# A change to a kernel

A Trainium2 kernel in raw Bass. Each change is traced through the code before it is run; then its result is given, and at the end why.

## The inputs

From the reference program:

~~~python
kernel_name = 'mk_adaln_d1_jaxref_r8_8c77eb'
~~~

The reference program's inputs, by name, type and shape:

~~~text
L0_attn_x: float32 [4, 512, 128]
L0_attn_Wd_q_w: float32 [128, 64]
L0_attn_Wd_q_b: float32 [64]
L0_attn_Wu_q_w: float32 [64, 128]
L0_attn_Wu_q_b: float32 [128]
L0_attn_Wq_r_w: float32 [64, 128]
L0_attn_Wq_r_b: float32 [128]
L0_attn_Wk_r_w: float32 [128, 128]
L0_attn_Wk_r_b: float32 [128]
L0_attn_Wd_kv_w: float32 [128, 64]
L0_attn_Wd_kv_b: float32 [64]
L0_attn_Wu_k_w: float32 [64, 128]
L0_attn_Wu_k_b: float32 [128]
L0_attn_Wu_v_w: float32 [64, 128]
L0_attn_Wu_v_b: float32 [128]
L0_attn_Wo_w: float32 [128, 128]
L0_attn_Wo_b: float32 [128]
L0_ffn_Wqkv: float32 [6, 128, 3072]
L0_ffn_q_scale: float32 [6, 64]
L0_ffn_k_scale: float32 [6, 64]
L0_ffn_Wo: float32 [6, 1024, 128]
L0_ffn_ln_g: float32 [6, 128]
L0_ffn_ln_b: float32 [6, 128]
L0_ffn_W1: float32 [6, 128, 682]
L0_ffn_b1: float32 [6, 682]
L0_ffn_W2: float32 [6, 341, 128]
L0_ffn_b2: float32 [6, 128]
L0_c: float32 [4, 128]
L0_wmod: float32 [128, 768]
~~~

## The kernel

This version passes the check below. Parts that the changes do not touch are left out, as marked.

~~~python
import itertools
from contextlib import ExitStack
import numpy as np
import concourse.bass as bass
from concourse import mybir
F32 = mybir.dt.float32
F32R = mybir.dt.float32r
BF16 = mybir.dt.bfloat16
ALU = mybir.AluOpType
ACT = mybir.ActivationFunctionType
AX_X = mybir.AxisListType.X
AX_XY = mybir.AxisListType.XY
P = 128
B, T, D = 4, 512, 128
TT = T // P
AH, AD = 16, 8
AQ = 64
AG = 4
NG = AH // AG
DEPTH, H, DH, WIN = 6, 16, 64, 32
INNER = H * DH
HP = H // 2
NWIN = T // WIN
# ... lines 24 to 26 left out
EPS = 1e-5
NEG = -1e30
# ... lines 29 to 35 stand in the diff
UT = 2 * MU
LT = 2 * B * UT
LB = 2 * B * TT
NT = DEPTH * LT
NB = DEPTH * LB
LAG = GT + 4
BATCH = 2 * TT
VEC = {}
for _n in ("bq_c", "bq_r", "bq_s", "bk_c", "bk_r", "bk_s", "b_o", "b_dq", "b_dkv"):
    VEC[_n] = len(VEC)
for _i in range(DEPTH):
    for _n in ("qs", "ks", "g", "b", "b2"):
# ... lines 48 to 54 left out
        self.engine, self.passed = engine, {}
    def wait_ge(self, sem, value):
        if value > self.passed.get(sem.name, 0):
            self.passed[sem.name] = value
            self.engine.wait_ge(sem, value)
class Ring:
# ... lines 61 to 72 left out
    def bank(self, *step):
        return self.banks[self.turn[step] % len(self.banks)]
    def fills(self, *step):
        return self.filled
    def empties(self, *step):
        return self.emptied[self.by[step]]
    def full(self, *step):
        return self.filled, self.turn[step] + 1
    def empty(self, *step):
        return self.empties(*step), self.nth[step]
# ... lines 83 to 103 left out
    "rT": dict(tensor=12.5, scalar=12.7),
}
def order_a(engine):
    timed = []
    def put(place, *step):
        if engine in PLACES_A[step[0]]:
            timed.append((place + PLACES_A[step[0]][engine], len(timed), step))
    for b in range(B):
        for kind in ("xT", "norm", "hT", "v", "oT", "proj", "norm2", "rT"):
# ... lines 113 to 131 left out
    return [("mod",)] * (engine in ("tensor", "vector", "scalar")) + [step for _, _, step in sorted(timed)]
def tile(n):
    i, n = divmod(n, LT)
    k, j = divmod(n, UT)
    return i, k // 2, k % 2, j // MU, (k % 2) * MU + j % MU
def where(n):
    i, n = divmod(n, LB)
    k, t = divmod(n, TT)
    return i, k // 2, k % 2, t
FIRST = tuple((0, kind, half) for kind, half in ((0, 0), (1, 0), (0, 1), (1, 1), ("v", 0), ("v", 1), ("w1", 0),
# ... lines 142 to 147 stand in the diff
    "square_sums": dict(tensor=0.1, scalar=0.4),
    "norms": dict(tensor=0.5, vector=0.7, scalar=0.85),
    "norm_parts": dict(gpsimd=0.85),
# ... lines 151 to 156 stand in the diff
    "move": dict(sync=0.8),
    "fetch": dict(sync=1.25),
    "values": dict(tensor=0.55, scalar=0.8, gpsimd=0.45, sync=0.9),
    "apply": dict(tensor=1.8, scalar=1.95),
    "product": dict(tensor=2.6, vector=2.95),
    "shifted": dict(scalar=3.25),
# ... lines 163 to 169 stand in the diff
    "write_out": dict(tensor=8.15, vector=7.9, scalar=8.35, sync=8.85),
}
def order_b(engine):
    timed = []
    def put(place, *step):
        timed.append((place + PLACES.get(step[0], {}).get(engine, 0.0), len(timed), step))
    for k, w in enumerate(FIRST):
# ... lines 177 to 181 left out
    put(-0.9, "load_w2", 0)
    for f in range(DEPTH * B):
# ... lines 184 to 199 stand in the diff
        for kind in ("shifted", "token_major", "statistics", "scaled", "feature_major", "down"):
            put(place, kind, f)
# ... lines 202 to 204 left out
        if f >= (DEPTH - 1) * B:
            put(place, "write_out", f - (DEPTH - 1) * B)
    for i in range(1, DEPTH):
        place = i * LB + START
        for half in range(2):
            late = (1 - half) * (TT - 1)
# ... lines 211 to 221 left out
def build(nc, a, scratch, out):
    ctx = ExitStack()
    sem = lambda name: ctx.enter_context(nc.semaphore(name))
    def sb(scope, name, shape, dt=F32):
        return scope.enter_context(nc.sbuf_tensor(name, shape, dt))
    psum = ctx.enter_context(nc.psum_tensor("psum", [P, 8, 512], F32))
    bank = lambda i: psum[:, i, :]
# ... lines 229 to 234 left out
    rT = sb(ctx, "rT", [P, B, T])
# ... lines 236 to 243 left out
    vec = lambda key, n=P: vecs[0:n, VEC[key]:VEC[key] + 1]
# ... lines 245 to 276 left out
    oG = wmod[:, 0:T]
    rden = sb(sa, "rden", [P, TT, AG])
# ... lines 279 to 285 stand in the diff
    wqk_hi = sb(ctx, "wqk_hi", [P, 2, 2, WCH], F32R)
    wqk_lo = sb(ctx, "wqk_lo", [P, 2, 2, WCH], F32R)
    wv_hi = sb(ctx, "wv_hi", [P, 2, WCH], F32R)
    wv_lo = sb(ctx, "wv_lo", [P, 2, WCH], F32R)
    wo = sb(ctx, "wo", [P, HP, D])
    w1_hi = sb(ctx, "w1_hi", [P, 2 * DI], F32R)
    w1_lo = sb(ctx, "w1_lo", [P, 2 * DI], F32R)
# ... lines 293 to 311 stand in the diff
    sdiff = sb(ctx, "sdiff", [P, HU, 2 * WIN])
    px = sb(ctx, "px", [P, 2, HU, WIN])
    pt = sb(ctx, "pt", [P, 2, HU, WIN])
    pxT = sb(ctx, "pxT", [P, 2, 2, HU, WIN])
    rd = sb(ctx, "rd", [P, HU])
    onT = sb(ctx, "onT", [P, MU, P])
    hn_hi = sb(ctx, "hn_hi", [P, T], F32R)
    hn_lo = sb(ctx, "hn_lo", [P, T], F32R)
    hid = sb(ctx, "hid", [P, NC, T])
    xs = hid[:, 1, :]
    hn = hid[:, 0, :]
# ... lines 323 to 329 left out
    for step in itertools.chain(plan_a["tensor"], plan_a["vector"], plan_a["scalar"]):
        nth_a.setdefault(step, sum(s[0] == step[0] for s in nth_a) + 1)
    for step in plan_a["tensor"]:
        if step[0] not in ("exps", "weighted"):
            bank_a.fill(*step)
    for step in plan_a["scalar"]:
        if step[0] in ("xT", "hT", "ct", "oT", "norm2", "rT"):
            bank_a.drain("act", *step)
    for step in plan_a["vector"]:
        if step[0] in ("mod", "rope", "v", "pack", "maxima", "peaks", "divide", "proj"):
# ... lines 340 to 359 left out
        kind, b = norms_a[k]
# ... lines 361 to 365 left out
    bank_n = ring("n", (2, 3))
    for step in plan["tensor"]:
        if step[0] in ("values", "apply", "token_major", "feature_major", "gate", "write_out", "product", "up", "down"):
            bank_b.fill(*step)
        if step[0] in ("square_sums", "norms", "norm_rows", "scale"):
            bank_n.fill(*step)
    for step in plan["scalar"]:
        if step[0] in ("values", "apply", "token_major", "feature_major", "gate", "write_out"):
            bank_b.drain("act", *step)
        if step[0] in ("square_sums", "norm_rows"):
            bank_n.drain("act", *step)
    for step in plan["vector"]:
        if step[0] in ("product", "up", "down"):
            bank_b.drain("dve", *step)
        if step[0] in ("norms", "scale"):
            bank_n.drain("dve", *step)
    loads = list(FIRST[:2]) + [step[1:] for step in plan["sync"] if step[0] == "load"]
    splits = [step[1:] for step in plan["gpsimd"] if step[0] == "split"]
    s_cb = sem("s_constants_b_loaded")
    s_wraw = [sem("s_wraw0_loaded"), sem("s_wraw1_loaded")]
    s_wo = [sem("s_wo0_loaded"), sem("s_wo1_loaded")]
    s_w2 = sem("s_w2_loaded")
# ... lines 388 to 400 stand in the diff
    s_v0 = [sem("s_v0_even"), sem("s_v0_odd")]
    s_rd = sem("s_rd")
    s_xs = sem("s_xs")
    s_statsb, s_mvb, s_var, s_rstdb, s_nmr, s_xnb = (sem(f"s_{n}_b") for n in ("stats", "mv", "var", "rstd", "nmr", "xn"))
    s_hn, s_hhi, s_hlo = sem("s_hn"), sem("s_hn_hi"), sem("s_hn_lo")
# ... lines 406 to 418 left out
        return s_v0[n % 2], 16 * sum(1 if m % TT == 0 else 2 for m in range(n % 2, n + 1, 2))
    def last_heads(i, which, half):
# ... lines 421 to 428 stand in the diff
            for t in range(TT):
                m = engine.transpose(into[:, t * P:(t + 1) * P], src(t), ident[:, :])
# ... lines 431 to 436 left out
        for step in plan_a["tensor"]:
# ... lines 438 to 491 left out
            elif kind == "exps":
# ... lines 493 to 496 left out
                for c in range(2):
                    t0 = (2 * half + c) * P
# ... lines 499 to 501 left out
            elif kind == "weighted":
# ... lines 503 to 506 left out
                for hh in range(AG):
                    m = engine.matmul(bank(6)[32 * hh:32 * hh + 32, :], vtok[:, b % 2, 2 * half + c, g * AG + hh, :],
                                      pT[:, half, hh, c, :], start=half == 0 and c == 0, stop=half == 1 and c == 1,
                                      skip_group_check=True)
# ... lines 511 to 529 left out
            elif kind == "rT":
# ... lines 531 to 534 left out
        pe.wait_ge(s_cb, 64)
        for step in plan["tensor"]:
            kind, *k = step
            if step in bank_b.turn:
                bk, fills = bank_b.bank(*step), bank_b.fills(*step)
            if kind == "heads":
                n, = k
                i, b, half, which, m_ = tile(n)
# ... lines 543 to 549 stand in the diff
                g, = k
                pe.wait_ge(s_sq, GT * (g + 1))
                pe.wait_ge(*bank_n.free(*step))
                for j in range(GT):
                    m = engine.matmul(bank_n.bank(*step)[SC * j:SC * (j + 1), :], pairsel[:, :], sq[:, (GT * g + j) % NSQ, :],
                                      start=True, stop=True)
                m.then_inc(bank_n.fills(*step), 1)
            elif kind == "norms":
                g, = k
                into = bank_n.bank(*step)
                pe.wait_ge(*bank_n.empty("square_sums", g))
                pe.wait_ge(*bank_n.free(*step))
                transpose_tiles(into, lambda t: nsq[:, t * P:(t + 1) * P]).then_inc(bank_n.fills(*step), 1)
            elif kind == "norm_rows":
                g, = k
                into = bank_n.bank(*step)
                pe.wait_ge(s_parts, g + 1)
                pe.wait_ge(*bank_n.free(*step))
                for t in range(TT):
                    m = engine.transpose(into[:, t * P:(t + 1) * P], rn2[:, t, :], ident[:, :])
# ... lines 570 to 594 stand in the diff
                i, b, half, t = where(n)
                pe.wait_ge(*split_done(i, "v", half))
                pe.wait_ge(*bank_b.free(*step))
                mm3(bk, [p_[:, b % 2, WIN + t * P:WIN + (t + 1) * P] for p_ in (xs_hi, xs_lo)],
                    [w_[:, half, :] for w_ in (wv_hi, wv_lo)]).then_inc(fills, 1)
            elif kind == "apply":
# ... lines 601 to 604 left out
                pe.wait_ge(*bank_b.empty("values", n))
                pe.wait_ge(*bank_b.free(*step))
                for j in range(MU):
# ... lines 608 to 614 stand in the diff
                n, = k
                i, b, half, t = where(n)
                pe.wait_ge(*bank_b.empty("apply", n))
                pe.wait_ge(s_wo[half], 16 * (i + 1))
                pe.wait_ge(*bank_b.free(*step))
                for j in range(MU):
                    m = engine.matmul(bk[:, 0:P], wo[:, half * MU + j, :], onT[:, j, :], start=j == 0, stop=j == MU - 1)
# ... lines 622 to 655 left out
    halves = ((slice(0, 64), 0), (slice(64, P), 1))
    mod_made = (s_mod, 8)
    def swapped_in(n):
        return s_swap[n // 2 % 2], 32 * (n // 4 + 1)
    def vector(engine):
# ... lines 661 to 670 left out
        for step in plan_a["vector"]:
            kind, *k = step
            if bank_a.turn.get(step) is not None:
                bk, empties = bank_a.bank(*step), bank_a.empties(*step)
# ... lines 675 to 752 left out
            elif kind == "divide":
# ... lines 754 to 764 left out
                engine.tensor_tensor(otok[:, :, g * AG:g * AG + AG, :], o[:, :, :, 0:AD], den, ALU.mult).then_inc(empties, 1)
            elif kind == "proj":
# ... lines 767 to 770 left out
                engine.tensor_scalar(yT[:, :], bk, vec("b_o"), mod[:, 2, b:b + 1], ALU.add, ALU.mult).then_inc(empties, 1)
                dve.wait_ge(*bank_a.empty("xT", b))
                dve.wait_ge(*bank_a.empty(*step))
                engine.tensor_tensor(xT[:, b, :], xT[:, b, :], yT[:, :], ALU.add).then_inc(s_x1, 1)
            elif kind == "norm2":
# ... lines 776 to 782 stand in the diff
            if step in bank_b.turn:
                bk, empties = bank_b.bank(*step), bank_b.empties(*step)
            if kind == "split":
                if splits.index(step[1:]) < NFIRST:
                    hi_, lo_ = w_parts[k[1]](k[2])
                    w_ = w_raw[:, loads.index(step[1:]) % 2, 0:hi_.shape[1]]
                    dve.wait_ge(*raw_loaded(*k))
# ... lines 790 to 812 stand in the diff
                dve.wait_ge(s_parts, g)
                dve.wait_ge(*bank_n.full(*step))
                engine.tensor_scalar(rn_x.rearrange("p (t k r) -> p t k r", t=TT, r=2), x_, 1e-24, None,
# ... lines 816 to 835 stand in the diff
                mb = smax[:, :].rearrange("p (k o) -> p k o", o=1).broadcast_to([P, HU, 2 * WIN])
                dve.wait_ge(s_scb, n + 1)
# ... lines 838 to 840 left out
                engine.tensor_tensor(sdiff[:, :, :], sv, mb, ALU.subtract).then_inc(s_sdiff, 1)
            elif kind == "sums":
                n, = k
                dve.wait_ge(s_px, n + 1)
                engine.tensor_reduce(rd[:, :], px[:, :, :, :].rearrange("p b k j -> p k b j"), AX_XY, ALU.add).then_inc(s_sum, 1)
# ... lines 846 to 854 left out
            elif kind == "product":
                n, = k
                i, b, half, t = where(n)
                r_ = rT[:, b, t * P:(t + 1) * P].rearrange("p (w s q) -> p w s q", w=2, s=2)
                if half:
                    dve.wait_ge(*bank_b.empty("product", n - TT))
                dve.wait_ge(*bank_b.full(*step))
                engine.tensor_tensor(r_, bk[:, 0:P].rearrange("p (s w q) -> p w s q", w=2, s=2), r_,
                                     ALU.add).then_inc(empties, 1)
            elif kind == "statistics":
# ... lines 865 to 868 left out
                    engine.bn_stats(stats[:, t, :], xn[:, t, :]).then_inc(s_statsb, 1)
# ... lines 870 to 879 stand in the diff
                dve.wait_ge(s_hlo, f + 1)
# ... lines 881 to 884 left out
                engine.scalar_tensor_tensor(out=hid[0:n, c, :], in0=bk[0:n, :], scalar=vec(("b1a", f // B, c), n),
                                            in1=hid[0:n, c, :], op0=ALU.add, op1=ALU.mult).then_inc(empties, 1)
            elif kind == "down":
                f, = k
                dve.wait_ge(*bank_b.full(*step))
                engine.scalar_tensor_tensor(out=rT[:, f % B, :], in0=bk, scalar=vec(("b2", f // B)), in1=rT[:, f % B, :],
                                            op0=ALU.add, op1=ALU.add).then_inc(empties, 1)
# ... lines 892 to 896 left out
    def scalar(engine):
# ... lines 898 to 902 left out
        for step in plan_a["scalar"]:
            kind, *k = step
            if bank_a.turn.get(step) is not None:
                bk, empties = bank_a.bank(*step), bank_a.empties(*step)
# ... lines 907 to 921 left out
            elif kind == "hT":
# ... lines 923 to 927 left out
                engine.activation(hT[:, :], bk, ACT.Identity, bias=mod[:, 0, b:b + 1],
                                  scale=mod[:, 1, b:b + 1]).then_inc(empties, 1)
# ... lines 930 to 942 left out
            elif kind == "exps":
# ... lines 944 to 947 left out
                engine.activation(pT[:, half, hh, :, :], psum[:, 2 * (e % 2):2 * (e % 2) + 2, :], ACT.Exp,
                                  scale=1.0 / float(np.sqrt(np.float32(AH + AQ + AQ)))).then_inc(s_exp, 1)
# ... lines 950 to 955 left out
            elif kind == "oT":
                act.wait_ge(*bank_a.full(*step))
                engine.copy(oT[:, :], bk).then_inc(empties, 1)
            elif kind == "rT":
# ... lines 960 to 962 left out
                engine.activation(rT[:, b, :], bk, ACT.Identity, bias=mod[:, 3, b:b + 1],
                                  scale=mod[:, 4, b:b + 1]).then_inc(empties, 1)
        act.wait_ge(*end_a)
        load_exp_ln()
        for step in plan["scalar"]:
            kind, *k = step
            if step in bank_b.turn:
# ... lines 970 to 976 stand in the diff
                    act.wait_ge(*bank_b.empty("down", f - B))
                for rows, late in halves:
# ... lines 979 to 989 stand in the diff
            elif kind == "square_sums":
                g, = k
                if g:
                    act.wait_ge(*bank_n.full("norms", g - 1))
                act.wait_ge(*bank_n.full(*step))
                engine.copy(nsq[:, :], bank_n.bank(*step)).then_inc(bank_n.empties(*step), 1)
            elif kind == "norms":
                g, = k
                act.wait_ge(*bank_n.empty(*step))
                engine.activation(rn_y, rn_x, ACT.Ln).then_inc(s_ln, 1)
                act.wait_ge(s_ln, g + 1)
# ... lines 1001 to 1025 stand in the diff
                    act.wait_ge(*bank_b.full("apply", n - 2))
                act.wait_ge(*bank_b.full(*step))
                engine.copy(v1[:, n % 2, :, :], bk.rearrange("p (h d) -> p h d", d=DH)).then_inc(empties, 1)
            elif kind == "apply":
                n, = k
                if n:
                    act.wait_ge(*bank_b.full("product", n - 1))
                act.wait_ge(*bank_b.full(*step))
# ... lines 1034 to 1040 stand in the diff
                engine.copy(xs[64:P, 0:1], zeroc[64:P, :])
                for rows, late in halves:
                    engine.copy(xs[rows, late:], rT[rows, f % B, 0:T - late]).then_inc(s_xs, 1)
            elif kind == "token_major":
                f, = k
                if f:
                    act.wait_ge(*bank_b.full("feature_major", f - 1))
                act.wait_ge(s_out, 16 * (f - (DEPTH - 1) * B))
                act.wait_ge(*bank_b.full(*step))
                engine.copy(xn_all, bk).then_inc(empties, 1)
            elif kind == "scaled":
                f, = k
                act.wait_ge(s_nmr, 2 * f + 2)
                for t in range(TT):
                    m = engine.activation(xn[:, t, :], xn[:, t, :], ACT.Identity, bias=shiftn[:, t:t + 1],
                                          scale=rstd[:, t:t + 1])
# ... lines 1057 to 1082 left out
    def gpsimd(engine):
# ... lines 1084 to 1090 left out
        for step in plan_a["gpsimd"]:
            kind, *k = step
            if kind == "pack":
# ... lines 1094 to 1102 left out
                for hh in range(AG):
                    rows = slice(32 * hh, 32 * hh + 32)
# ... lines 1105 to 1107 left out
            elif kind in ("norm", "norm2"):
# ... lines 1109 to 1119 left out
                engine.tensor_tensor(shiftn[:, :], mv[:, :, 0], rstd[:, :], ALU.mult).then_inc(s_rstd, 1)
                pool.wait_ge(s_rstd, 4 * n + 3)
                engine.tensor_scalar(shiftn[:, :], shiftn[:, :], -1.0, None, ALU.mult).then_inc(s_rstd, 1)
# ... lines 1123 to 1125 left out
                        engine.memset(k3[:, par, :, :, :].bitcast(F32), 0.0).then_inc(s_fill, 1)
        pool.wait_ge(*end_a)
# ... lines 1128 to 1141 stand in the diff
                if splits.index(step[1:]) >= NFIRST:
                    i, w, half = k
                    hi_, lo_ = w_parts[w](half)
                    w_ = w_raw[:, loads.index(step[1:]) % 2, 0:hi_.shape[1]]
                    pool.wait_ge(*raw_loaded(*k))
                    if w == "v":
                        pool.wait_ge(*bank_b.full("values", last_unit(i - 1, half)))
                    elif w == "w1":
                        pool.wait_ge(*bank_b.full("up", i * B - 1, NC - 1))
                    else:
                        pool.wait_ge(s_heads, last_heads(i - 1, w, half) + 1)
                    engine.tensor_copy(hi_, w_).then_inc(s_split_p, 1)
                    pool.wait_ge(*split_begun(*k))
                    engine.tensor_tensor(lo_, w_, hi_.bitcast(F32), ALU.subtract).then_inc(s_split_p, 1)
            elif kind == "sums":
                n, = k
# ... lines 1158 to 1190 stand in the diff
                    if n >= 2:
                        pool.wait_ge(*bank_b.full("apply", n - 2))
                    engine.memset(v0[0:WIN, n % 2, :, :], 0.0).then_inc(s_v0z, 1)
            elif kind == "statistics":
                f, = k
                pool.wait_ge(s_mvb, TT * (f + 1))
                engine.tensor_scalar(rstd[:, :], mv[:, :, 1], EPS, None, ALU.add).then_inc(s_var, 1)
# ... lines 1198 to 1200 left out
                engine.tensor_tensor(shiftn[:, :], mv[:, :, 0], rstd[:, :], ALU.mult).then_inc(s_nmr, 1)
                pool.wait_ge(s_nmr, 2 * f + 1)
                engine.tensor_scalar(shiftn[:, :], shiftn[:, :], -1.0, None, ALU.mult).then_inc(s_nmr, 1)
    def sync(engine):
        sp = Once(engine)
# ... lines 1206 to 1224 left out
        engine.dma_start(bv[:, :], a["bv"].rearrange("(o n) -> o n", o=1).broadcast_to([P, D])).then_inc(s_a, 16)
# ... lines 1226 to 1228 left out
        engine.dma_start(onesc[:, :], a["onesc"]).then_inc(s_a, 16)
        engine.dma_start(lam[:, :], a["lam"]).then_inc(s_a, 16)
# ... lines 1231 to 1240 stand in the diff
                load(*k)
            elif kind == "load_wo":
                i, half = k
                if i:
                    sp.wait_ge(*bank_b.full("product", last_unit(i - 1, half)))
                engine.dma_start(wo[:, half * HP // 2:(half + 1) * HP // 2, :],
                                 a["wo"][i, half * WCH:(half + 1) * WCH].rearrange("(m p) d -> p m d", p=P)
                                 ).then_inc(s_wo[half], 16)
            elif kind == "load_w2":
                i, = k
                if i:
                    sp.wait_ge(*bank_b.full("down", i * B - 1))
                for c, (c0, n) in enumerate(DI_CHUNKS):
# ... lines 1254 to 1264 stand in the diff
                    sp.wait_ge(s_pxT[n % 2], 32 * (n // 2))
                sp.wait_ge(s_pt, n + 1)
                engine.dma_start(scratch[n % 2], pt[:, :, :, :].rearrange("p b k q -> p (b k q)")).then_inc(s_moved[n % 2], 16)
            elif kind == "fetch":
                n, = k
                if n:
                    sp.wait_ge(*bank_b.full("apply", n - 1))
                else:
                    sp.wait_ge(s_fill_d, 2)
                sp.wait_ge(s_moved[n % 2], 16 * (n // 2 + 1))
                for w_ in range(2):
# ... lines 1276 to 1278 left out
            elif kind == "values":
                n, = k
                now, last = v1[:, n % 2, :, :], v1[:, 1 - n % 2, :, :]
# ... lines 1282 to 1300 left out
def constants():
# ... lines 1302 to 1321 left out
    c.update(selg=selg, onesc=onesc, lam=lam)
    half = np.arange(0, DH, 2, dtype=f)
    inv_freq = (f(1.0) / f(10000.0) ** (half / f(DH))).astype(f)
    t = np.arange(T, dtype=f)
    fr = (t[:, None] * inv_freq[None, :]).astype(f)
    fr = np.concatenate([fr, fr], -1)
    base = ((half + f(0.4 * DH)) / f(1.4 * DH)).astype(f)
    power = ((t - T // 2) / f(WIN // 2)).astype(f)
    sc = (base[None, :] ** power[:, None]).astype(f)
    sc = np.concatenate([sc, sc], -1)
# ... lines 1332 to 1339 stand in the diff
    c["pairsel"] = pairsel
    selr = np.zeros((P, 4, P), f)
    for k in range(4):
        for hp in range(2):
            for part in range(2):
                selr[8 * part + 2 * k + hp, k, 64 * hp:64 * hp + 64] = 1
# ... lines 1346 to 1355 stand in the diff
    from concourse.bass_utils import run_bass_kernel_spmd
    x = {k.replace("L0_", ""): np.ascontiguousarray(v) for k, v in inputs.items()}
    pair = np.arange(D).reshape(-1, 2)[:, ::-1].reshape(-1)
    turn = np.arange(DH).reshape(2, -1).T.reshape(-1)
    wqkv = x["ffn_Wqkv"].reshape(DEPTH, D, 3 * H, DH)
    wqkv = np.concatenate([wqkv[:, :, :2 * H][..., turn], wqkv[:, :, 2 * H:]], axis=2).reshape(DEPTH, D, 3 * INNER)
    arrays = constants()
    vecs = np.zeros((P, NVEC), np.float32)
    def put(key, v):
        vecs[0:len(v), VEC[key]] = v
# ... lines 1366 to 1399 left out
~~~

## The check

Each version is built for the chip and then run in the instruction-level simulator with its race detector on. The run must end, and the outputs must be finite and agree with the reference within bounds. A version can fail by a data race, a semaphore race, a deadlock, NaN or inf, wrong values, a read of memory that it has not written, or a refusal by the build. The simulator fills memory that was never written with NaN and refuses most reads of bytes that still belong to an earlier tile.

## Change 1, to the kernel above

~~~diff
--- before.py
+++ after.py
@@ -29,7 +29,8 @@
 EXP_LN = 6
 GT = 4
 WCH = INNER // 2
-NRAW, NSWAP, NSQ = 4, 4, 4
+NROT, NSWAP, NSQ = 4, 4, 4
+NRQ = 4
 SC = 32
 HU = H // 2
 MU = HU // 2
@@ -142,6 +143,7 @@
                                                  ("w1", 1)))
 START, UP = 7.6, 0.0
 PLACES = {
+    "shift_parts": dict(gpsimd=0.0),
     "heads": dict(tensor=-0.2, vector=0.35, scalar=0.0),
     "swap": dict(sync=0.65),
     "rotate": dict(gpsimd=1.9),
@@ -151,6 +153,7 @@
     "norm_rows": dict(tensor=1.1, scalar=1.45),
     "scale": dict(tensor=3.7, vector=4.0),
     "mask": dict(scalar=-0.45),
+    "weigh": dict(gpsimd=0.3),
     "scores": dict(tensor=-0.25, vector=0.2, scalar=0.35),
     "sums": dict(vector=0.55, gpsimd=0.7),
     "blocks": dict(vector=1.0),
@@ -163,7 +166,7 @@
     "token_major": dict(tensor=3.65, scalar=3.75),
     "statistics": dict(vector=4.1, gpsimd=4.05),
     "scaled": dict(scalar=4.9),
-    "feature_major": dict(tensor=5.2, vector=5.75, scalar=5.5),
+    "feature_major": dict(tensor=5.2, gpsimd=5.75, scalar=5.5),
     "gate": dict(tensor=5.9, scalar=6.15),
     "up": dict(tensor=6.45, vector=6.35),
     "down": dict(tensor=6.7, vector=7.2),
@@ -184,16 +187,17 @@
         put(f * UT - 0.6 if f else -0.8, "shift_parts", f)
     for n in range(NT):
         put(n / 2, "heads", n)
-        put(n / 2, "scale", n)
+        if tile(n)[3]:
+            put(n / 2, "scale", n)
     for n in range(0, NT, 2):
         put(n / 2 + 0.5, "swap", n)
         put(n / 2 + 0.5, "rotate", n)
         put(n / 2 + 0.5, "rotate", n + 1)
     for g in range(NT // GT):
-        for kind in ("square_sums", "norms", "norm_parts", "norm_rows"):
+        for kind in ("square_sums", "norms", "norm_parts") + ("norm_rows",) * (g % 2):
             put(GT * (g + 1) / 2 - 0.5, kind, g)
     for n in range(NB):
-        for kind in ("mask", "scores", "sums", "blocks", "move", "fetch", "values", "apply", "product"):
+        for kind in ("mask", "scores", "weigh", "sums", "blocks", "move", "fetch", "values", "apply", "product"):
             put(n + START, kind, n)
     for f in range(DEPTH * B):
         place = (f + 1) * BATCH + START - 1
@@ -279,7 +283,7 @@
     oT = sb(sa, "oT", [P, T])
     yT = sb(sa, "yT", [P, T])
     sa.close()
-    masks = sb(ctx, "masks", [P, 2, 512], BF16)
+    masks = sb(ctx, "masks", [P, 2, 2 * WIN])
     tabs = sb(ctx, "tabs", [P, 4, T])
     pairsel = sb(ctx, "pairsel", [P, SC])
     w_raw = sb(ctx, "w_raw", [P, 2, WCH])
@@ -293,19 +297,20 @@
     w2 = sb(ctx, "w2", [P, NC, D])
     xs_hi = sb(ctx, "xs_hi", [P, 2, WIN + T], F32R)
     xs_lo = sb(ctx, "xs_lo", [P, 2, WIN + T], F32R)
-    raw = sb(ctx, "raw", [P, NRAW, T])
+    turned = sb(ctx, "turned", [P, NROT, 2, T])
     swapped = sb(ctx, "swapped", [P, NSWAP, T])
     sq = sb(ctx, "sq", [P, NSQ, T])
-    u = sb(ctx, "u", [P, 2 * GT, T])
+    u = sb(ctx, "u", [P, GT, T])
     nsq = sb(ctx, "nsq", [P, T])
     mhalf = sb(ctx, "mhalf", [P, TT])
     rq = sb(ctx, "rq", [P, 3, TT * 2 * GT])
     rn2 = sb(ctx, "rn2", [P, TT, P])
     rn_x, rn_y, rn_t = (rq[:, j, :] for j in range(3))
+    rqs = sb(ctx, "rqs", [P, NRQ, TT, HU])
     rnT = sb(ctx, "rnT", [P, 2, T], F32R)
     selr = sb(ctx, "selr", [P, GT, P], F32R)
-    qz = sb(ctx, "qz", [P, HP, NWIN, 2, WIN])
-    kT = sb(ctx, "kT", [P, HP, WIN + T])
+    qT = sb(ctx, "qT", [P, HP, T])
+    kz = sb(ctx, "kz", [P, HP, 2, WIN + T])
     v1 = sb(ctx, "v1", [P, 2, HU, DH])
     v0 = sb(ctx, "v0", [P, 2, HU, DH])
     smax = sb(ctx, "smax", [P, HU])
@@ -388,13 +393,14 @@
     s_fill_p, s_fill_d = sem("s_fills_pool"), sem("s_fills_dve")
     s_split_d, s_split_p = sem("s_split_dve"), sem("s_split_pool")
     s_xhi, s_xlo = sem("s_xs_hi"), sem("s_xs_lo")
-    s_heads, s_raw, s_sq, s_cos = sem("s_heads"), sem("s_raw"), sem("s_sq"), sem("s_cos")
+    s_heads, s_sq, s_turned = sem("s_heads"), sem("s_sq"), sem("s_turned")
     s_swap = [sem(f"s_swap{k}") for k in range(NSWAP // 2)]
-    s_sin, s_rot = sem("s_sin"), sem("s_rotated")
+    s_rot = sem("s_rotated")
     s_ln, s_y0 = sem("s_ln"), sem("s_rnorm_guess")
     s_newton, s_parts = sem("s_rnorm_op"), sem("s_rn_parts")
     s_mask = sem("s_mask")
     s_scb, s_smax, s_sdiff, s_px = sem("s_scores"), sem("s_smax"), sem("s_sdiff"), sem("s_px")
+    s_weigh = sem("s_weighed")
     s_sum, s_pn, s_pt = sem("s_prob_sums"), sem("s_pn"), sem("s_pt")
     s_moved, s_pxT = ([sem(f"s_{n}_{k}") for k in ("even", "odd")] for n in ("moved", "pxT"))
     s_v0z = sem("s_v0_zeros")
@@ -421,8 +427,10 @@
         return i * LT + (B - 1) * 2 * UT + half * UT + which * MU + MU - 1
     def last_unit(i, half):
         return i * LB + (B - 1) * BATCH + half * TT + TT - 1
-    def scaled_tile(n, j):
-        return (n // TT) * UT + MU + j
+    def query_tile(n, j):
+        return (n // TT) * UT + j
+    def newton(g):
+        return g // 2 * 8 + g % 2 * 3
     def tensor(engine):
         pe = Once(engine)
         def transpose_tiles(into, src):
@@ -543,7 +551,7 @@
                 cols = slice((m_ % MU) * P, (m_ % MU + 1) * P)
                 pe.wait_ge(s_xlo, 2 * (i * B + b + 1))
                 pe.wait_ge(*split_done(i, which, half))
-                pe.wait_ge(s_cos, n - 1)
+                pe.wait_ge(s_turned, n - 1)
                 mm3(bank(n % 2), (wqk_hi[:, which, half, cols], wqk_lo[:, which, half, cols]),
                     (xs_hi[:, b % 2, WIN:], xs_lo[:, b % 2, WIN:])).then_inc(s_heads, 1)
             elif kind == "square_sums":
@@ -570,25 +578,24 @@
                 m.then_inc(bank_n.fills(*step), 1)
             elif kind == "scale":
                 n, = k
-                pe.wait_ge(s_fill_p, 5)
+                pe.wait_ge(s_fill_p, 4)
                 pe.wait_ge(*bank_n.empty("norm_rows", n // GT))
                 pe.wait_ge(*bank_n.free(*step))
-                engine.matmul(bank_n.bank(*step), selr[:, n % GT, :], rnT[:, (n // GT) % 2, :], start=True,
+                engine.matmul(bank_n.bank(*step), selr[:, n % GT, :], rnT[:, n // UT % 2, :], start=True,
                               stop=True).then_inc(bank_n.fills(*step), 1)
             elif kind == "scores":
                 n, = k
                 _, _, half, t = where(n)
                 pe.wait_ge(s_mask, n + 1)
                 for j in range(MU):
-                    pe.wait_ge(*bank_n.empty("scale", scaled_tile(n, j)))
-                    for s_ in range(2):
-                        for w_ in range(2):
-                            win, m_ = 4 * t + 2 * w_ + s_, half * MU + j
-                            last = j == MU - 1 and s_ == 1 and w_ == 1
-                            m = engine.matmul(bank(4)[64 * w_:64 * w_ + 64, (j * 2 + s_) * 64:][:, 0:64],
-                                              qz[:, m_, win, :, :].rearrange("p h q -> p (h q)"),
-                                              kT[:, m_, win * WIN:(win + 2) * WIN], start=False, stop=last,
-                                              skip_group_check=True)
+                    m_ = half * MU + j
+                    pe.wait_ge(s_rot, query_tile(n, j) + 1)
+                    pe.wait_ge(*bank_n.empty("scale", query_tile(n, j) + MU))
+                    for w_ in range(4):
+                        t0 = (4 * t + w_) * WIN
+                        m = engine.matmul(bank(4)[WIN * w_:WIN * (w_ + 1), j * P:(j + 1) * P], qT[:, m_, t0:t0 + WIN],
+                                          kz[:, m_, :, t0:t0 + 2 * WIN], start=False, stop=j == MU - 1 and w_ == 3,
+                                          skip_group_check=True)
                 m.then_inc(s_scb, 1)
             elif kind == "values":
                 n, = k
@@ -608,7 +615,7 @@
                     for s_ in range(2):
                         for hp in range(2):
                             m = engine.matmul(bk[64 * hp:64 * hp + 64, (2 * j + s_) * 64:(2 * j + s_) * 64 + 64],
-                                              (v1 if s_ else v0)[:, n % 2, 2 * j + hp, :], pxT[:, hp, :, 2 * j + s_, :],
+                                              (v1 if s_ else v0)[:, n % 2, 2 * j + hp, :], pxT[:, s_, :, 2 * j + hp, :],
                                               start=True, stop=True)
                 m.then_inc(fills, 1)
             elif kind == "product":
@@ -776,7 +783,7 @@
                 dve.wait_ge(*bank_a.full(*step))
                 moments(step, lambda t: bk[:, t * P:(t + 1) * P])
         dve.wait_ge(*end_a)
-        engine.memset(qz[:, :, :, :, :], 0.0).then_inc(s_fill_d, 1)
+        engine.memset(kz[:, :, :, :], 0.0).then_inc(s_fill_d, 1)
         engine.memset(pxT[:, :, :, :, :], 0.0).then_inc(s_fill_d, 1)
         for step in plan["vector"]:
             kind, *k = step
@@ -790,23 +797,17 @@
                     engine.tensor_copy(hi_, w_).then_inc(s_split_d, 1)
                     dve.wait_ge(*split_begun(*k))
                     engine.tensor_tensor(lo_, w_, hi_.bitcast(F32), ALU.subtract).then_inc(s_split_d, 1)
-            elif kind == "shift_parts":
-                f, = k
-                for j, (rows, late) in enumerate(halves):
-                    hi_, lo_ = (w_[rows, f % 2, WIN + late:] for w_ in (xs_hi, xs_lo))
-                    dve.wait_ge(s_xhi, 2 * f + j + 1)
-                    engine.tensor_tensor(lo_, rT[rows, f % B, 0:T - late], hi_.bitcast(F32), ALU.subtract).then_inc(s_xlo, 1)
             elif kind == "heads":
                 n, = k
                 i, _, _, which, _ = tile(n)
-                slot = n % (2 * GT)
+                both = bank(n % 2).rearrange("p (o q) -> p o q", o=1).broadcast_to([P, 2, T])
                 dve.wait_ge(s_cb, 64)
-                dve.wait_ge(s_fill_p, 6)
-                if n >= 2 * GT:
-                    dve.wait_ge(*bank_n.empty("scale", n - 2 * GT))
+                dve.wait_ge(s_fill_p, 4)
+                dve.wait_ge(s_rot, n - NROT + 1)
                 dve.wait_ge(s_sq, n + 1)
-                engine.scalar_tensor_tensor(out=u[:, slot, :], in0=bank(n % 2), scalar=vec(("ks" if which else "qs", i)),
-                                            in1=tabs[:, 2 * which, :], op0=ALU.mult, op1=ALU.mult).then_inc(s_cos, 1)
+                engine.scalar_tensor_tensor(out=turned[:, n % NROT, :, :], in0=both, scalar=vec(("ks" if which else "qs", i)),
+                                            in1=tabs[:, 2 * which:2 * which + 2, :], op0=ALU.mult,
+                                            op1=ALU.mult).then_inc(s_turned, 1)
             elif kind == "norms":
                 g, = k
                 x_ = bank_n.bank(*step).rearrange("p (t k r) -> p t k r", t=TT, r=SC)[:, :, :, 0:2]
@@ -816,20 +817,16 @@
                                      ALU.max).then_inc(bank_n.empties(*step), 1)
             elif kind == "scale":
                 n, = k
-                _, _, half, which, m_ = tile(n)
-                slot, nb, r_ = n % (2 * GT), bank_n.bank(*step), n // (2 * UT)
+                _, _, half, _, m_ = tile(n)
+                nb, r_ = bank_n.bank(*step), n // (2 * UT)
                 dve.wait_ge(s_fill_d, 1)
                 dve.wait_ge(s_rot, n + 1)
                 dve.wait_ge(s_scb, (r_ - 1) * BATCH + half * TT + TT)
                 dve.wait_ge(*bank_n.full(*step))
-                if which == 0:
-                    for hp in range(2):
-                        s_ = slice(64 * hp, 64 * hp + 64)
-                        m = engine.tensor_tensor(qz[s_, m_, :, hp, :], u[s_, slot, :].rearrange("p (w q) -> p w q", q=WIN),
-                                                 nb[s_, :].rearrange("p (w q) -> p w q", q=WIN), ALU.mult)
-                    m.then_inc(bank_n.empties(*step), 1)
-                else:
-                    engine.tensor_tensor(kT[:, m_, WIN:], u[:, slot, :], nb, ALU.mult).then_inc(bank_n.empties(*step), 1)
+                for hp in range(2):
+                    s_ = slice(64 * hp, 64 * hp + 64)
+                    m = engine.tensor_tensor(kz[s_, m_, hp, WIN:], u[s_, n % GT, :], nb[s_, :], ALU.mult)
+                m.then_inc(bank_n.empties(*step), 1)
             elif kind == "scores":
                 n, = k
                 sv = bank(4).rearrange("p (k j) -> p k j", j=2 * WIN)
@@ -870,10 +867,6 @@
                 dve.wait_ge(s_statsb, TT * (f + 1))
                 for t in range(TT):
                     engine.bn_aggr(mv[:, t, :], stats[:, t, :]).then_inc(s_mvb, 1)
-            elif kind == "feature_major":
-                f, = k
-                dve.wait_ge(s_hhi, f + 1)
-                engine.tensor_tensor(hn_lo[:, :], hn, hn_hi[:, :].bitcast(F32), ALU.subtract).then_inc(s_hlo, 1)
             elif kind == "up":
                 f, c = k
                 n = DI_CHUNKS[c][1]
@@ -970,7 +963,7 @@
                 bk, empties = bank_b.bank(*step), bank_b.empties(*step)
             if kind == "shift_parts":
                 f, = k
-                act.wait_ge(s_fill_p, 4)
+                act.wait_ge(s_fill_p, 3)
                 if f >= 2:
                     act.wait_ge(*bank_b.full("values", (f - 2) * BATCH + BATCH - 1))
                 if f >= B:
@@ -979,11 +972,7 @@
                     engine.copy(xs_hi[rows, f % 2, WIN + late:], rT[rows, f % B, 0:T - late]).then_inc(s_xhi, 1)
             elif kind == "heads":
                 n, = k
-                i, _, _, which, _ = tile(n)
-                if n >= NRAW:
-                    act.wait_ge(*swapped_in(n - NRAW))
                 act.wait_ge(s_heads, n + 1)
-                engine.mul(raw[:, n % NRAW, :], bank(n % 2), vec(("ks" if which else "qs", i))).then_inc(s_raw, 1)
                 if n >= NSQ:
                     act.wait_ge(*bank_n.full("square_sums", (n - NSQ) // GT))
                 engine.activation(sq[:, n % NSQ, :], bank(n % 2), ACT.Square).then_inc(s_sq, 1)
@@ -1001,25 +990,25 @@
                 engine.activation(rn_y, rn_y, ACT.Exp, scale=-0.5).then_inc(s_y0, 1)
             elif kind == "norm_rows":
                 g, = k
-                if g >= 2:
-                    act.wait_ge(*bank_n.full("scale", (g - 2) * GT + GT - 1))
+                if g >= 4:
+                    act.wait_ge(*bank_n.full("scale", (g - 4) * GT + GT - 1))
                 act.wait_ge(*bank_n.full(*step))
-                engine.copy(rnT[:, g % 2, :], bank_n.bank(*step)).then_inc(bank_n.empties(*step), 1)
+                engine.copy(rnT[:, g // 2 % 2, :], bank_n.bank(*step)).then_inc(bank_n.empties(*step), 1)
             elif kind == "mask":
                 n, = k
-                act.wait_ge(s_fill_p, 6)
+                mask = masks[:, 1 if n % TT == 0 else 0, :].rearrange("p (o j) -> p o j", o=1).broadcast_to([P, HU, 2 * WIN])
+                act.wait_ge(s_cb, 64)
                 act.wait_ge(s_sdiff, n)
-                engine.copy(bank(4), masks[:, 1 if n % TT == 0 else 0, :]).then_inc(s_mask, 1)
+                engine.copy(bank(4).rearrange("p (k j) -> p k j", j=2 * WIN), mask).then_inc(s_mask, 1)
             elif kind == "scores":
                 n, = k
                 act.wait_ge(s_pt, n)
-                act.wait_ge(s_sdiff, n + 1)
+                act.wait_ge(s_weigh, n + 1)
                 engine.activation(px[:, :, :, :].rearrange("p b k j -> p k b j"),
                                   sdiff[:, :, :].rearrange("p k (j b) -> p k b j", b=2), ACT.Exp,
                                   scale=8.0).then_inc(s_px, 1)
             elif kind == "values":
                 n, = k
-                act.wait_ge(s_fill_p, 7)
                 if n:
                     act.wait_ge(*v0_loaded(n - 1))
                 if n >= 2:
@@ -1034,7 +1023,7 @@
                 engine.copy(onT[:, :, :].rearrange("p k c -> p (k c)"), bk).then_inc(empties, 1)
             elif kind == "shifted":
                 f, = k
-                act.wait_ge(s_fill_p, 4)
+                act.wait_ge(s_fill_p, 1)
                 if f:
                     act.wait_ge(*bank_b.full("down", f - 1))
                 act.wait_ge(*bank_b.empty("product", f * BATCH + BATCH - 1))
@@ -1128,14 +1117,12 @@
         engine.memset(zeroc[:, :], 0.0).then_inc(s_fill_p, 1)
         engine.memset(xs_hi[:, :, 0:WIN + 1].bitcast(F32), 0.0).then_inc(s_fill_p, 1)
         engine.memset(xs_lo[:, :, 0:WIN + 1].bitcast(F32), 0.0).then_inc(s_fill_p, 1)
-        engine.memset(kT[:, :, 0:WIN], 0.0).then_inc(s_fill_p, 1)
         pool.wait_ge(s_const, 32)
         pool.wait_ge(s_cb, 64)
-        engine.tensor_copy(selr[:, :, :].rearrange("k g p -> k (g p)"), u[:, 0, :]).then_inc(s_fill_p, 1)
-        engine.tensor_copy(masks[:, :, :], u[:, 1:3, :]).then_inc(s_fill_p, 1)
+        engine.tensor_copy(selr[:, :, :].rearrange("k g p -> k (g p)"), turned[:, 0, 0, :]).then_inc(s_fill_p, 1)
         engine.memset(mhalf[:, :], -0.5).then_inc(s_fill_p, 1)
         engine.memset(rn2[:, :, :], 0.0).then_inc(s_fill_p, 1)
-        pool.wait_ge(s_fill_p, 8)
+        pool.wait_ge(s_fill_p, 6)
         for step in plan["gpsimd"]:
             kind, *k = step
             if kind == "split":
@@ -1158,33 +1145,57 @@
                 pool.wait_ge(s_rd, n + 1)
                 r_ = rd[:, :].rearrange("p (b k j) -> p b k j", b=1, j=1).broadcast_to([P, 2, HU, WIN])
                 engine.tensor_tensor(px[:, :, :, :], px[:, :, :, :], r_, ALU.mult).then_inc(s_pn, 1)
+            elif kind == "shift_parts":
+                f, = k
+                for j, (rows, late) in enumerate(halves):
+                    hi_, lo_ = (w_[rows, f % 2, WIN + late:] for w_ in (xs_hi, xs_lo))
+                    pool.wait_ge(s_xhi, 2 * f + j + 1)
+                    engine.tensor_tensor(lo_, rT[rows, f % B, 0:T - late], hi_.bitcast(F32), ALU.subtract).then_inc(s_xlo, 1)
+            elif kind == "feature_major":
+                f, = k
+                pool.wait_ge(s_hhi, f + 1)
+                engine.tensor_tensor(hn_lo[:, :], hn, hn_hi[:, :].bitcast(F32), ALU.subtract).then_inc(s_hlo, 1)
+            elif kind == "weigh":
+                n, = k
+                r_ = rqs[:, n // TT % NRQ, n % TT, :].rearrange("p (k o) -> p k o", o=1).broadcast_to([P, HU, 2 * WIN])
+                pool.wait_ge(s_parts, 2 * (n // TT) + 1)
+                pool.wait_ge(s_sdiff, n + 1)
+                engine.tensor_tensor(sdiff[:, :, :], sdiff[:, :, :], r_, ALU.mult).then_inc(s_weigh, 1)
             elif kind == "rotate":
                 n, = k
-                which, slot, s_ = tile(n)[3], n % (2 * GT), n % NSWAP
+                _, _, half, which, m_ = tile(n)
                 pool.wait_ge(*swapped_in(n))
-                engine.tensor_tensor(swapped[:, s_, :], swapped[:, s_, :], tabs[:, 2 * which + 1, :],
-                                     ALU.mult).then_inc(s_sin, 1)
-                pool.wait_ge(s_sin, n + 1)
-                pool.wait_ge(s_cos, n + 1)
-                engine.tensor_tensor(u[:, slot, :], u[:, slot, :], swapped[:, s_, :], ALU.add).then_inc(s_rot, 1)
+                pool.wait_ge(s_turned, n + 1)
+                if which:
+                    if n >= UT:
+                        pool.wait_ge(*bank_n.empty("scale", n - UT))
+                else:
+                    pool.wait_ge(s_scb, (n // (2 * UT) - 1) * BATCH + half * TT + TT)
+                engine.tensor_tensor(u[:, n % GT, :] if which else qT[:, m_, :], turned[:, n % NROT, 0, :],
+                                     swapped[:, n % NSWAP, :], ALU.add).then_inc(s_rot, 1)
             elif kind == "norm_parts":
                 g, = k
                 r_hi, r_lo = rn2[:, :, 0:2 * GT], rn2[:, :, 2 * GT:4 * GT]
                 r_ = rn_t.rearrange("p (t h) -> p t h", t=TT)
                 pool.wait_ge(s_y0, g + 1)
                 engine.tensor_tensor(rn_t, rn_x, rn_y, ALU.mult).then_inc(s_newton, 1)
-                pool.wait_ge(s_newton, 5 * g + 1)
+                pool.wait_ge(s_newton, newton(g) + 1)
                 engine.tensor_tensor(rn_t, rn_t, rn_y, ALU.mult).then_inc(s_newton, 1)
-                pool.wait_ge(s_newton, 5 * g + 2)
+                pool.wait_ge(s_newton, newton(g) + 2)
                 engine.tensor_scalar(rn_t, rn_t, -0.5, 1.5, ALU.mult, ALU.add).then_inc(s_newton, 1)
-                pool.wait_ge(s_newton, 5 * g + 3)
-                engine.tensor_tensor(rn_t, rn_t, rn_y, ALU.mult).then_inc(s_newton, 1)
-                pool.wait_ge(s_newton, 5 * g + 4)
-                if g:
-                    pool.wait_ge(*bank_n.full("norm_rows", g - 1))
-                engine.tensor_copy(r_hi.bitcast(F32R), r_).then_inc(s_newton, 1)
-                pool.wait_ge(s_newton, 5 * g + 5)
-                engine.tensor_tensor(r_lo, r_, r_hi, ALU.subtract).then_inc(s_parts, 1)
+                pool.wait_ge(s_newton, newton(g) + 3)
+                if g % 2:
+                    engine.tensor_tensor(rn_t, rn_t, rn_y, ALU.mult).then_inc(s_newton, 1)
+                    pool.wait_ge(s_newton, newton(g) + 4)
+                    if g >= 2:
+                        pool.wait_ge(*bank_n.full("norm_rows", g - 2))
+                    engine.tensor_copy(r_hi.bitcast(F32R), r_).then_inc(s_newton, 1)
+                    pool.wait_ge(s_newton, newton(g) + 5)
+                    engine.tensor_tensor(r_lo, r_, r_hi, ALU.subtract).then_inc(s_parts, 1)
+                else:
+                    pool.wait_ge(s_weigh, TT * (g // 2 - NRQ + 1))
+                    engine.tensor_tensor(rqs[:, g // 2 % NRQ, :, :].rearrange("p t h -> p (t h)"), rn_t, rn_y,
+                                         ALU.mult).then_inc(s_parts, 1)
             elif kind == "values":
                 n, = k
                 if n % TT == 0:
@@ -1231,10 +1242,10 @@
         sp.wait_ge(*end_a)
         load(*FIRST[0])
         load(*FIRST[1])
-        engine.dma_start(u[:, 1:3, :], a["masks"]).then_inc(s_cb, 16)
+        engine.dma_start(masks[:, :, :], a["masks"]).then_inc(s_cb, 16)
         engine.dma_start(tabs[:, :, :], a["tabs"]).then_inc(s_cb, 16)
         engine.dma_start(pairsel[:, :], a["pairsel"]).then_inc(s_cb, 16)
-        engine.dma_start(u[:, 0, :], a["selr"].rearrange("k g p -> k (g p)")).then_inc(s_cb, 16)
+        engine.dma_start(turned[:, 0, 0, :], a["selr"].rearrange("k g p -> k (g p)")).then_inc(s_cb, 16)
         for step in plan["sync"]:
             kind, *k = step
             if kind == "load":
@@ -1254,11 +1265,11 @@
                     engine.dma_start(w2[0:n, c, :], a["w2"][i, c0:c0 + n, :]).then_inc(s_w2, 16)
             elif kind == "swap":
                 n, = k
-                r_, s_ = n % NRAW, n % NSWAP
-                sp.wait_ge(s_raw, n + 2)
+                r_, s_ = n % NROT, n % NSWAP
+                sp.wait_ge(s_turned, n + 2)
                 sp.wait_ge(s_rot, n - 2)
                 for odd in range(2):
-                    engine.dma_start(swapped[1 - odd::2, s_:s_ + 2, :], raw[odd::2, r_:r_ + 2, :]).then_inc(s_swap[s_ // 2], 16)
+                    engine.dma_start(swapped[1 - odd::2, s_:s_ + 2, :], turned[odd::2, r_:r_ + 2, 1, :]).then_inc(s_swap[s_ // 2], 16)
             elif kind == "move":
                 n, = k
                 if n >= 2:
@@ -1332,8 +1343,9 @@
     inv = (f(1.0) / sc).astype(f)
     s2 = np.where(np.arange(DH) < DH // 2, -1, 1).astype(f)
     two = lambda z: np.tile(z.astype(f).T[np.arange(DH).reshape(2, -1).T.reshape(-1)], (2, 1))
-    c["tabs"] = np.ascontiguousarray(np.stack([two(np.cos(fr) * sc), two(np.sin(fr) * sc * s2),
-                                               two(np.cos(fr) * inv), two(np.sin(fr) * inv * s2)], axis=1))
+    over = np.arange(P) ^ 1
+    c["tabs"] = np.ascontiguousarray(np.stack([two(np.cos(fr) * sc), two(np.sin(fr) * sc * s2)[over],
+                                               two(np.cos(fr) * inv), two(np.sin(fr) * inv * s2)[over]], axis=1))
     pairsel = np.zeros((P, SC), f)
     pairsel[0:64, 0] = 1
     pairsel[64:, 1] = 1
@@ -1346,10 +1358,10 @@
     c["selr"] = selr
     q, j = np.arange(WIN)[:, None], np.arange(2 * WIN)[None, :]
     ok = (j >= q) & (j <= q + WIN)
-    masks = np.zeros((P, 2, 4, 2, 2 * WIN), f)
-    masks[:] = np.where(np.tile(ok, (4, 1)), 0.0, NEG)[:, None, None, None, :]
-    masks[0:64, 1, :, 0, 0:WIN] = NEG
-    c["masks"] = masks.reshape(P, 2, 512)
+    masks = np.zeros((P, 2, 2 * WIN), f)
+    masks[:] = np.where(np.tile(ok, (4, 1)), 0.0, NEG)[:, None, :]
+    masks[0:WIN, 1, 0:WIN] = NEG
+    c["masks"] = masks
     return c
 def kernel(**inputs):
     import concourse.bacc as bacc
~~~

### Trace

1. Hunks in order.
- Constants: NRAW becomes NROT = 4, and NRQ = 4 is new.
- PLACES: `shift_parts` and `feature_major` move to gpsimd, and `weigh` is new.
- order_b: `scale` runs for key tiles only and `norm_rows` for odd g only.
- SBUF: `masks` becomes fp32 [P,2,64]; `turned`, `rqs`, `qT` and `kz` are new; `u` halves.
- Semaphores: s_turned and s_weigh are added; s_raw, s_cos and s_sin go. Helpers `query_tile` and `newton` are new.
- PE: `heads` waits on s_turned; `scale` changes its rnT slot; `scores` goes to 32-partition outputs in bank 4; `apply` changes its pxT index.
- DVE: `kz` memset; `heads` becomes a two-table scalar_tensor_tensor with a broadcast PSUM input; `scale` writes kz.
- ACT: the raw mul goes; rnT slot, mask broadcast and s_fill_p counts change.
- Pool: six fills, the moved steps, `weigh`, `rotate`, split `norm_parts`.
- SP: `masks` and `selr` destinations, swap source. Host: tabs, masks.

2. Constants. HU = 8, MU = 4, UT = 8, LT = 64, LB = 32, BATCH = 8, GT = 4. Tiles 0-3 are queries of half 0, tiles 4-7 keys, so even g is a query group and odd g a key group. Query and key pairing matches the new filters.

3. Space. Bytes per partition: masks 2048→512; raw 8192→turned 16384; u 16384→8192; rqs +512; qz 8·16·2·32·4 = 32768→qT 16384; kT 8·544·4 = 17408→kz 34816. Net: −1536 +8192 −8192 +512 −16384 +17408 = 0. No growth.

4. s_fill_p. New values: zeroc 1, xs_hi 2, xs_lo 3, selr 4, mhalf 5, rn2 6. Does each waiter get what it reads? PE `scale` waits 4 for selr. DVE `heads` waits 4, so `turned[:, 0, 0, :]` is overwritten only after the selr copy. ACT `shift_parts` waits 3 and `shifted` waits 1 for zeroc. The Trainium skill (GPSIMD Engine Reference) warns that consecutive Pool instructions are not a barrier between Q7 cores. Each fill is a full-partition instruction, complete only when all eight cores finish. The thresholds sit on a single-engine counter, in the same form as the old 4, 5, 6. ACT `values` drops its wait for 7, which covered mhalf; the printed body copies a bank into v1 and reads no filled tensor. Pool waits for 6 before its loop. Closed.

5. `turned`, `swapped` and bank n%2. DVE `heads` n waits `s_rot, n - NROT + 1`: n = 4 waits 1, which is rotate 0, the reader of slot 0. The swap DMA also reads `turned[..., 1, :]`, and rotate 0 waited `swapped_in(0)` = (s_swap[0], 32), so both DMAs had finished. Swap n waits `s_turned, n + 2` for tiles n and n+1, and `s_rot, n - 2`: n = 4 needs rotates 0 and 1, the readers of slots 0-1. PE `heads` n waits `s_turned, n - 1`, DVE heads n−2, which itself waited s_sq. ACT and DVE reads of the bank stay apart through `dve.wait_ge(s_sq, n + 1)`. All ordered.

6. Operand of DVE `heads`. in0 is one PSUM tensor [P,2,512] with step 0, in1 is SBUF, the scalar is an SBUF pointer, and all start at partition 0. One PSUM input is allowed, and each operand has two free dims. Values: `turned[p,1]` = raw[p]·tab[p^1], swapped to p^1, gives swapped[q] = raw[q^1]·tab[q], the old product. The `over` permutation supplies that.

7. `u` and `qT`. Key tile n writes slot n%4 after `empty("scale", n - UT)`: n = 12 waits on scale 4, slot 0. First key tile is 4 (<8, no wait). Query rotate n = 16 (half 0) waits s_scb 4, the scores units 0-3 that read `qT[:, 0..3]`; n = 24 waits 8. PE `scores` waits `s_rot, query_tile + 1` and scale of tile +MU. Reads and rewrites are fenced.

8. `kz` padding. The old `kT[:, :, 0:WIN]` memset goes, but the DVE memset clears all of kz, and `scale` waits `s_fill_d, 1`. Off-head halves stay zero, so the 128-row contraction separates hp. Last window t0 = 480 reads 480:544, in range.

9. Scores matmul. Output `bank(4)[32·w_ : +32, j·128 : +128]`, lhsT [128,32], rhs [128,2,64], 128 columns. Start partitions are 0, 32, 64, 96; the Trainium skill (TensorE: Matmul & The Clock Gate) lists these as valid tile positions, tied to the output's start partition. Layout is partition = token, k = 2j+hp. With `start=False` onto the ACT-written mask, is the mask added or overwritten? The Trainium skill (PSUM — Partial Sum Buffer) says it adds where the bit is set. Every partition and all 512 columns of bank 4 are written, the same footprint as before, and no new start=True lands there. The mask's first-window rows 0:32 are window w_ = 0, keys 0:32. The mask write is 4-byte and waits s_cb 64.

10. Newton and parts. newton(0..3) = 0, 3, 8, 11: even g adds 3, odd g adds 5, consistent. s_parts gains one per group, so `s_parts, g + 1` holds. rn2 rewrite at g = 3 waits norm_rows 1. rnT slot `g // 2 % 2` is 0 for g = 1, 1 for g = 3, and `n // UT % 2` agrees for n = 4-7 and 12-15. g = 5 waits scale 7. `rqs` slot g//2 % 4 is written after s_weigh ≥ 4(g/2−3); g = 8 needs weighs 0-3. `weigh` n waits s_parts 2(n//4)+1, group 2(n//4). The h index 2k+r equals 2j+hp.

11. Deadlock on Pool? norm_parts 8 sits at 17.5+0.85, weigh 3 at 10.9, earlier. Rotate 12 at 8.4 waits scale 4: DVE 6.0, PE 5.7, after norm_rows 1 at PE 4.6. Rotate 16 at 10.4 waits scores 3, PE place 10.35, needing the mask and sdiff 2 (DVE 9.8), and earlier Pool steps only. PE steps before 10.35 include heads 21 (10.3), which needs DVE heads 19 and rotate 15 (9.4). DVE heads 20 at 10.35 waits rotate 16, so PE scores 3 must not need later DVE work: sdiff 2 is earlier. `shift_parts` f on Pool at 8f−0.6 (−0.8 for f = 0) precedes PE heads at 8f−0.2. No cycle appears.

12. `sdiff` chain. DVE subtracts, Pool multiplies after s_sdiff, ACT exps after s_weigh. The DVE waits before the rewrite (lines 838-840) are left out. Scaling after the max by a positive rq keeps the argument ≤ 0; masked entries give about −8e30·rq, finite unless rq exceeds 4e7, and exp gives 0.

13. Probability transposition. Old layout: partition (w_, hp, q), k = (j, s_). New: partition (win = 2w'+s_, q), k = (j, hp). The 32-blocks keep their shape with hp and s_ exchanged, and `pxT[:, s_, :, 2*j+hp, :]` exchanges exactly those. The `blocks` and `fetch` bodies are left out. Moved `shift_parts` and `feature_major` keep their waits and semaphores; Pool already writes F32R tensors in `split` with SBUF operands only. The rT rewrite by `product` follows s_xlo through PE heads.

14. Forecast. No certain fault follows from the printed lines. The riskiest new access is the DVE overwrite of `turned` against the swap DMA and the selr staging, closed by `dve.wait_ge(s_rot, n - NROT + 1)` and `s_fill_p, 4`. Remaining risk lies in a build refusal of the broadcast PSUM operand or the partition-96 output, then in races behind omitted lines. The version is expected to pass.

Verdict before the run: it passes the check (chance of passing: 62 in 100).

### Result

The version failed with a data race.

~~~text
RaceCondition: Serialization hazard (Pool instruction with Q7 core 4 reading SBUF partitions 64-79 then Pool instruction with Q7 core 0 reading SBUF partitions 64-79): the earlier instruction is Pool instruction #139 and engine Pool is only synchronized with Pool instructions through #138 when the current instruction issues; two Q7 cores both reading, or both writing, the same 16 SBUF partitions at the same time can corrupt data and hang the Pool engine (seen on trn2 hardware). Make the Pool engine wait for the earlier instruction's completion before it issues the current one.
Earlier instruction:
I-25928 :  PL TensorTensor wait:S[s_turned]>=10 out=[dt.float32@qT_set+2560:[[4096, 128], [1, 512]]] in=[dt.float32@turned_set+1024:[[4096, 128], [1, 512]], dt.float32@swapped_set+512:[[2048, 128], [1, 512]]] op=AluOpType.add  update:S[s_rotated]++1
Current instruction:
I-25932 :  PL TensorTensor wait:S[s_xs_hi]>=4 out=[dt.float32r@xs_lo_set+70209:[[1088, 64], [1, 511]]] in=[dt.float32@rT_set+131584:[[2048, 64], [1, 511]], dt.float32@xs_hi_set+70209:[[1088, 64], [1, 511]]] op=AluOpType.subtract  update:S[s_xs_lo]++1
~~~

## Trying a fix

The message pairs Pool #139, the query `rotate` on partitions 0-127, with the `shift_parts` subtraction waiting for `s_xs_hi` at 4. As 4 = 2f+j+1, that is f = 1, j = 1, rows 64-127. Cores are counted from the operand's start, so partitions 64-79 belong to core 4 in #139 and to core 0 in the subtraction. The wait `pool.wait_ge(s_xhi, 2 * f + j + 1)` does not cover #139; Pool is synchronized through #138. Moving `shift_parts` to gpsimd brought this in. The next full-width Pool instruction meets the reverse pairing. A repair must make Pool wait for completion on both sides of the upper half. `s_xlo` serves on both, whatever step stands next to it. No other printed Pool step after `end_a` starts above partition 0.

~~~diff
--- before.py
+++ after.py
@@ -1150,6 +1150,8 @@
                 for j, (rows, late) in enumerate(halves):
                     hi_, lo_ = (w_[rows, f % 2, WIN + late:] for w_ in (xs_hi, xs_lo))
+                    pool.wait_ge(s_xlo, 2 * f + j)
                     pool.wait_ge(s_xhi, 2 * f + j + 1)
                     engine.tensor_tensor(lo_, rT[rows, f % B, 0:T - late], hi_.bitcast(F32), ALU.subtract).then_inc(s_xlo, 1)
+                pool.wait_ge(s_xlo, 2 * f + 2)
             elif kind == "feature_major":
                 f, = k
~~~

The lower half leaves `s_xlo` at 2f+1 and completes after #139, so the upper half starts with nothing earlier on Pool unfinished. The wait for 2f+2 protects the next full-width instruction. Each wait counts only increments of Pool instructions already issued, so it adds no cycle by itself, and no space changes. The remaining risks are a detector that does not take the lower half's completion as covering #139, and a fault in left-out lines that this one hid. Chance of passing: 80 in 100.

The patched version passed the check.

The run shows that with the two waits on `s_xlo` the reported hazard is gone and that nothing else stops the check; the wait before the upper half is the one that separates the reported pair, and the wait after it covers the reverse pairing; the patched version was not run on a chip. It is a cure: Pool truly waits. No run tests either wait alone. At j = 0 the wait adds nothing, since 2f has been passed. "A repair must make Pool wait" holds only while Pool keeps the upper half. Overlap between Pool instructions around that half is given up.

## Why change 1 failed

The deciding rule comes from the message: two Q7 cores must not both read, or both write, the same 16 partitions at once. No bytes need be shared. The Trainium skill (GPSIMD Engine Reference) agrees that consecutive Pool instructions do not hold the cores together. Before the change the VectorE ran both halves, so no Pool instruction started at partition 64 here.

The trace in hindsight. Step 13 went wrong: "Moved `shift_parts` and `feature_major` keep their waits and semaphores; Pool already writes F32R tensors in `split` with SBUF operands only." The facts in that sentence hold, but the step checked only dtype and memory, and assumed that waits sufficient on VectorE suffice on GpSimd. It looked at neither the start partition nor the Pool neighbours.

The printed `halves = ((slice(0, 64), 0), (slice(64, P), 1))` shows the start partition. The places show the neighbours: `shift_parts` 1 sits at 8 − 0.6 = 7.4, after `rotate` 8 and 9 at 4.5 + 1.9 = 6.4 and beside `rotate` 10 at 5.5 + 1.9 = 7.4. The moved step had no wait for Pool's own work; the patched version has one on each side of the upper half.

Step 4 cited the warning about Q7 cores but applied it only to the fills; step 11 placed this step only to look for deadlock. The fill counts of step 4 hold. Step 14 inherited the gap of step 13: it named the overwrite of `turned` as the riskiest new access, found no certain fault and expected a pass.

To carry over. When an instruction moves to GpSimd, compare the start partition of every operand with those of the Pool instructions before and after it that may be in flight together with it. Where two of them put different Q7 cores on the same 16 partitions, both reading or both writing, confirm a wait for completion between them, even where they share no bytes.
